# A change to a kernel

A Trainium2 kernel in raw Bass. Each change is traced through the code before it is run; then its result is given, and at the end why.

## The inputs

From the reference program:

~~~python
kernel_name = 'mk_adaln_d1_jaxref_r8_88c12a'
_drawn_inputs = setup_inputs
def setup_inputs(seed: int=0):
    np.random.seed(seed)
    _w = jnp.asarray
    def _L0_attn_setup():
        import math
        import jax, jax.numpy as jnp
        import numpy as np
        B, T, D = (2, 256, 256)
        NH, NKV = (32, 8)
        HD = D // NH
        key = jax.random.key(seed)
        kx, kq, kk, kv, ko = jax.random.split(key, 5)
        s = 1.0 / math.sqrt(D)
        return {'x': jax.random.normal(kx, (B, T, D), dtype=jnp.float32), 'wq': jax.random.normal(kq, (D, NH * HD), dtype=jnp.float32) * s, 'wk': jax.random.normal(kk, (D, NKV * HD), dtype=jnp.float32) * s, 'wv': jax.random.normal(kv, (D, NKV * HD), dtype=jnp.float32) * s, 'wo': jax.random.normal(ko, (NH * HD, D), dtype=jnp.float32) * s}
    _L0_attn_in = _L0_attn_setup()
    def _L0_ffn_setup():
        import jax, jax.numpy as jnp
        import numpy as np
        TOP_K = 4
        key = jax.random.key(seed)
        ks = jax.random.split(key, 8)
        B, S, D, E, H, HS = (2, 256, 256, 16, 128, 512)
        scaled = lambda k, shape, fan: jax.random.normal(k, shape, jnp.float32) * fan ** (-0.5)
        return {'x': jax.random.normal(ks[0], (B, S, D), jnp.float32), 'w_router': scaled(ks[1], (D, E), D), 'we1': scaled(ks[2], (E, D, H), D), 'we3': scaled(ks[3], (E, D, H), D), 'we2': scaled(ks[4], (E, H, D), H), 'ws1': scaled(ks[5], (D, HS), D), 'ws3': scaled(ks[6], (D, HS), D), 'ws2': scaled(ks[7], (HS, D), HS)}
    _L0_ffn_in = _L0_ffn_setup()
    _L0_c = _w((lambda *s: np.random.randn(*s).astype(np.float32) * 0.05)(2, 256))
    _L0_wmod = _w((lambda *s: np.random.randn(*s).astype(np.float32) * 0.05)(256, 6 * 256) * 256 ** (-0.5))
    _d = {'L0_attn_x': _L0_attn_in['x'], 'L0_attn_wq': _L0_attn_in['wq'], 'L0_attn_wk': _L0_attn_in['wk'], 'L0_attn_wv': _L0_attn_in['wv'], 'L0_attn_wo': _L0_attn_in['wo'], 'L0_ffn_w_router': _L0_ffn_in['w_router'], 'L0_ffn_we1': _L0_ffn_in['we1'], 'L0_ffn_we3': _L0_ffn_in['we3'], 'L0_ffn_we2': _L0_ffn_in['we2'], 'L0_ffn_ws1': _L0_ffn_in['ws1'], 'L0_ffn_ws3': _L0_ffn_in['ws3'], 'L0_ffn_ws2': _L0_ffn_in['ws2'], 'L0_c': _L0_c, 'L0_wmod': _L0_wmod}
    _x0 = _d['L0_attn_x']
    _d['L0_attn_x'] = jax.random.normal(jax.random.fold_in(jax.random.key(seed), 1), (2, 1024, 256), dtype=_x0.dtype)
    del _x0
    return _d
def setup_inputs(seed=0):
    import zlib
    import numpy as np
    out = dict(_drawn_inputs(seed))
    spreads = {}
    factors = {}
    for name, (base, spread) in spreads.items():
        noise = np.random.default_rng([zlib.crc32(name.encode()), seed]).standard_normal(out[name].shape)
        drawn = base * np.exp(spread * noise) if base else spread * noise
        out[name] = jnp.asarray(drawn.astype(out[name].dtype))
    for name, factor in factors.items():
        out[name] = (out[name] * factor).astype(out[name].dtype)
    return out
~~~

## The kernel

This version passes the check below. Parts that the changes do not touch are left out, as marked.

~~~python
from contextlib import ExitStack
import concourse.bass as bass
from concourse import mybir
F32 = mybir.dt.float32
F32R = mybir.dt.float32r
BF16 = mybir.dt.bfloat16
U32 = mybir.dt.uint32
ALU = mybir.AluOpType
ACT = mybir.ActivationFunctionType
AX = mybir.AxisListType
P = 128
B, T, D = 2, 1024, 256
NH, NKV, HD = 32, 8, 8
REP = NH // NKV
DC = D // P
TT = 512
TJ = TT // P
NT = B * T // P
GROUPS = B * NKV
TC = T // P
E, H, HS, TOPK = 16, 128, 512, 4
NE = E + HS // H
NEARLY = 4
NLATE = NE - NEARLY
WCOLS = DC * 2 * H + D
W13 = DC * 2 * H
EPS = 1e-5
SCALE = HD ** -0.5
LEAST = -3.0e38
MASKED = -1.0e30
PROD = 4 * HD
STACK = PROD + 2
STEPS = [(0, c, c * P) for c in range(TC // 2)] + [(1, c, max(0, c - TC // 2) * P) for c in range(TC)]
NSTEP = len(STEPS)
def max_units():
    units = []
    for i in range(TC):
        n, key, part = i + 1, 0, 0
        while n >= 4:
            units += [(i, h, 1, key, 4 * P, part) for h in range(REP)]
            n, key, part = n - 4, key + 4 * P, part + 1
        if n >= 2:
            units += [(i, h, 2, key, 2 * P, part) for h in (0, 2)]
            n, key, part = n - 2, key + 2 * P, part + 1
        if n:
            units += [(i, 0, 4, key, P, part)]
    return units
UNITS = max_units()
NU = len(UNITS)
PARTS = 1 + max(u[5] for u in UNITS)
NB = 3
PER_STEP = NU // NSTEP
AHEAD = 2 * PER_STEP
LAG = 2
assert NU % NB == 0 and NU % NSTEP == 0 and NSTEP % (LAG + 1) == 0 and PER_STEP == 3
class Chain:
    def __init__(self, eng, sem, start):
        self.eng, self.sem, self.count, self.start = eng, sem, 0, start
    def link(self, ins):
        self.count += 1
        ins.then_inc(self.sem, 1)
        self.eng.wait_ge(self.sem, self.start + self.count)
def block_kernel(nc, x_in, wq_in, wk_in, wv_in, wo_in, wr_in, we1_in, we3_in, we2_in,
                 ws1_in, ws3_in, ws2_in, c_in, wmod_in, out):
    q_dram = nc.dram_tensor("q_parts", (2, GROUPS * REP * HD, T), F32, kind="Internal").ap()
    k_dram = nc.dram_tensor("k_parts", (2, GROUPS * HD, T), F32, kind="Internal").ap()
    y_dram = nc.dram_tensor("y_sums", (GROUPS, P, T), F32, kind="Internal").ap()
    r_dram = nc.dram_tensor("row_reciprocals", (B, NH, T), F32, kind="Internal").ap()
    x_view = x_in.rearrange("b (n p) d -> p (b n) d", p=P)
    out_view = out.rearrange("b (n p) d -> p (b n) d", p=P)
    whole = ExitStack()
    with whole:
        def sb(stack, name, shape, dt):
            return stack.enter_context(nc.sbuf_tensor(name, shape, dt))
        def sem(name):
            return whole.enter_context(nc.semaphore(name))
        psum = whole.enter_context(nc.psum_tensor("psum", [P, 8, 512], F32))
        bank = [psum[:, i, :] for i in range(8)]
        x_sb = sb(whole, "x_sb", [P, NT, D], F32)
        w_hi = sb(whole, "w_hi", [P, NEARLY, WCOLS], F32R)
        w_lo = sb(whole, "w_lo", [P, NEARLY, WCOLS], F32R)
        gate = sb(whole, "gate", [P, 2, B, D], F32)
        modc = sb(whole, "modc", [P, B, 2, DC, 2], F32)
        ident = sb(whole, "ident", [P, P], F32)
        ident_b = sb(whole, "ident_b", [P, P], BF16)
        wo_sb = sb(whole, "wo_sb", [P, DC, D], F32)
        wr_sb = sb(whole, "wr_sb", [P, DC, E], F32)
        stats = sb(whole, "stats", [P, NT, 6], F32)
        mv = sb(whole, "mv", [P, NT, 2], F32)
        sd = sb(whole, "sd", [P, NT], F32)
        rstd = sb(whole, "rstd", [P, NT], F32)
        def settled(eng):
            eng.sem_inc(passed, 1)
        passed = sem("passed")
        def moments(dve, link, tile):
            settled(dve)
            for j in range(TJ):
                ins = dve.bn_stats(stats[:, tile + j, :], x_sb[:, tile + j, :])
            link(ins)
        def deviations(dve, link, sqrt_ready, sqrt_done):
            settled(dve)
            for j in range(NT):
                ins = dve.bn_aggr(mv[:, j, :], stats[:, j, :])
            link(ins)
            dve.tensor_scalar(sd[:, :], mv[:, :, 1], EPS, None, ALU.add).then_inc(sqrt_ready, 1)
            dve.wait_ge(sqrt_done, 1)
            link(dve.reciprocal(rstd[:, :], sd[:, :]))
        def normalise(dve, tile, xn):
            for j in range(TJ):
                ins = dve.tensor_scalar(xn[:, j, :], x_sb[:, tile + j, :], mv[:, tile + j, 0:1],
                                        rstd[:, bass.ds(tile + j, 1)], ALU.subtract, ALU.mult)
            return ins
        attn = ExitStack()
        qa, qb = [[sb(attn, f"{n}{k}", [P, REP, T], F32R) for k in range(2)] for n in ("qa", "qb")]
        ka, kb = [[sb(attn, f"{n}{k}", [P, T], F32R) for k in range(2)] for n in ("ka", "kb")]
        v_all = sb(attn, "v_all", [P, GROUPS, TC, HD], F32)
        pro = ExitStack()
        wq_sb = sb(pro, "wq_sb", [P, DC, NH * HD], F32)
        wk_sb = sb(pro, "wk_sb", [P, DC, NKV * HD], F32)
        wv_sb = sb(pro, "wv_sb", [P, DC, NKV * HD], F32)
        wmod_sb = sb(pro, "wmod_sb", [P, DC, 6 * D], F32)
        c_sb = sb(pro, "c_sb", [P, DC, B], F32)
        c_rep = sb(pro, "c_rep", [P, DC, B, P], F32)
        g_sign = sb(pro, "g_sign", [P, 2, B, D], F32)
        g_size = sb(pro, "g_size", [P, 2, B, D], F32)
        xn = sb(pro, "xn", [P, 2, TJ, D], F32)
        h_t = sb(pro, "h_t", [P, 2, DC, TT], F32)
        k_parts = sb(pro, "k_parts_sb", [NKV * HD, 2, 2, TT], F32)
        q_parts = [w[:].rearrange("p e n -> p (e n)")[:, 0:2 * DC * TT].rearrange("p (a m t) -> p a m t", a=2, m=DC)
                   for w in (w_hi, w_lo)]
        c_in_s, wmod_s, wqkv_s = sem("c_loaded"), sem("wmod_loaded"), sem("wqkv_loaded")
        x_s = [sem(f"x_loaded_{k}") for k in range(2 * B)]
        consts_s, c_silu, c_repd = sem("consts_ready"), sem("c_silu"), sem("c_repeated")
        modc_mm, gate_mm, mod_done = sem("modc_mm"), sem("gate_mm"), sem("mod_done")
        d1 = sem("dve_chain1")
        var1, sqrt1, xn1 = sem("var1_ready"), sem("sqrt1_done"), sem("xn1_ready")
        xt_full, ht_ready = sem("xt_full"), sem("ht_ready")
        q_full, k_full, v_full = sem("q_full"), sem("k_full"), sem("v_full")
        hi_done, lo_done, v_done = sem("qk_high_done"), sem("qk_low_done"), sem("v_done")
        qk_out = [sem(f"qk_out_{k}") for k in range(2)]
        OUTS1 = 16 * (2 * DC + 2)
        zeros_s = sem("stacks_zeroed")
        MODCOLS = [1, 0, 4, 3]
        QKV = DC + 1
        with nc.Block() as block:
            @block.sync
            def _(sp):
                sp.dma_start(c_sb[:, :, 0], c_in[0, :].rearrange("(c p) -> p c", p=P),
                             allow_slow_non_contiguous=True).then_inc(c_in_s, 16)
                sp.dma_start(c_sb[:, :, 1], c_in[1, :].rearrange("(c p) -> p c", p=P),
                             allow_slow_non_contiguous=True).then_inc(c_in_s, 16)
                for q in range(4):
                    sp.dma_start(x_sb[:, q * TJ:(q + 1) * TJ, :], x_view[:, q * TJ:(q + 1) * TJ, :]).then_inc(x_s[q], 16)
                sp.dma_start(wq_sb[:], wq_in.rearrange("(c p) n -> p c n", p=P)).then_inc(wqkv_s, 16)
                sp.dma_start(wk_sb[:], wk_in.rearrange("(c p) n -> p c n", p=P)).then_inc(wqkv_s, 16)
                sp.dma_start(wv_sb[:], wv_in.rearrange("(c p) n -> p c n", p=P)).then_inc(wqkv_s, 16)
                sp.dma_start(wo_sb[:], wo_in.rearrange("(c p) n -> p c n", p=P)).then_inc(wqkv_s, 16)
# ... lines 158 to 174 left out
            def _(pool):
                pool.dma_start(wmod_sb[:], wmod_in.rearrange("(c p) n -> p c n", p=P)).then_inc(wmod_s, 16)
                pool.memset(ident[:], 0.0).then_inc(consts_s, 1)
                pool.memset(ident_b[:], 0.0).then_inc(consts_s, 1)
                pool.wait_ge(consts_s, 2)
                for m in (ident, ident_b):
                    pool.affine_select(out=m[:, :], in_=m[:, :], compare_op=ALU.not_equal, fill=1.0, base=0,
                                       pattern=[[-1, P]], channel_multiplier=1).then_inc(consts_s, 1)
                for tile in ka + kb + qa + qb:
                    pool.memset(tile[:].bitcast(F32), 0.0).then_inc(zeros_s, 1)
# ... lines 185 to 251 left out
                last.then_inc(gate_mm, 1)
            @block.vector
            def _(dve):
                dve.sem_inc(v_done, 1)
                dve.sem_inc(lo_done, QKV)
                chain = Chain(dve, d1, 0)
                for q in range(2 * B):
                    dve.wait_ge(x_s[q], 16)
                    moments(dve, chain.link, q * TJ)
                dve.wait_ge(c_silu, 1)
                dve.tensor_copy(c_rep[:], c_sb[:].unsqueeze(3).to_broadcast([P, DC, B, P])).then_inc(c_repd, 1)
                deviations(dve, chain.link, var1, sqrt1)
                dve.wait_ge(modc_mm, 1)
                for norm in range(2):
                    cols = bank[5][:, 8 * norm:8 * norm + 8].rearrange("p (k c b) -> p b c k", k=2, c=DC)
                    ins = dve.tensor_copy(modc[:, :, norm, :, :], cols)
                chain.link(ins)
                dve.tensor_scalar(modc[:, :, :, :, 0], modc[:, :, :, :, 0], 1.0, None, ALU.add).then_inc(mod_done, 1)
                dve.wait_ge(mod_done, 1)
                with dve.Fori(0, B) as b:
                    for half in range(2):
                        normalise(dve, b * TC + half * TJ, xn[:, half]).then_inc(xn1, 1)
                    for half in range(2):
                        n = 2 * b + half + 1
                        for c in range(DC):
                            dve.wait_ge(xt_full, DC * (n - 1) + c + 1)
                            dve.tensor_scalar(h_t[:, half, c, :], bank[6 * half + c][:], modc[:, b, 0, c, 0:1],
                                              modc[:, b, 0, c, 1:2], ALU.mult, ALU.add).then_inc(ht_ready, 1)
                    for half in range(2):
                        n = 2 * b + half + 1
                        for m in range(DC):
                            dve.wait_ge(hi_done, QKV * (n - 1) + m + 1)
                            dve.tensor_tensor(out=q_parts[half][:, 1, m, :], in0=bank[2 + m][:],
                                              in1=q_parts[half][:, 0, m, :].bitcast(F32), op=ALU.subtract).then_inc(lo_done, 1)
                        dve.wait_ge(hi_done, QKV * n)
                        dve.tensor_tensor(out=k_parts[:, half, 1, :].bitcast(F32R), in0=bank[4][0:NKV * HD, :],
                                          in1=k_parts[:, half, 0, :], op=ALU.subtract).then_inc(lo_done, 1)
                        dve.wait_ge(v_full, n)
                        dve.tensor_copy(v_all[:, bass.ds(b * NKV, NKV), half * TJ:(half + 1) * TJ, :]
                                        .rearrange("p g j d -> p j g d"),
                                        bank[5][:, 0:TJ * NKV * HD].rearrange("p (j g d) -> p j g d", j=TJ, g=NKV))\
                           .then_inc(v_done, 1)
                dve.wait_ge(gate_mm, 1)
                rows = psum[:, 6:8, :].rearrange("p g (b d) -> p g b d", b=B)
                dve.tensor_scalar(g_sign[:], rows, 0.0, 2.0, ALU.is_ge, ALU.mult)
                chain.link(dve.tensor_scalar(g_size[:], rows, -1.0, 0.25, ALU.mult, ALU.max))
                chain.link(dve.tensor_tensor(out=g_size[:], in0=g_size[:], in1=rows, op=ALU.max))
                for g in range(2):
                    ins = dve.scalar_tensor_tensor(out=gate[:, g, :, :], in0=g_sign[:, g, :, :], scalar=-1.0,
                                                   in1=g_size[:, g, :, :], op0=ALU.add, op1=ALU.mult)
                chain.link(ins)
                dve.tensor_scalar(gate[:, 1, :, :], gate[:, 1, :, :], 1.0 / (TOPK + 1), None, ALU.mult)
        pro.close()
        core = ExitStack()
        probs = sb(core, "probs", [P, LAG + 1, REP, TT], F32)
        v_aug = sb(core, "v_aug", [P, 2, TC, 32], F32)
        y_sb = sb(core, "y_sb", [P, 2, TT], F32)
        max_parts = sb(core, "max_parts", [P, REP, TC, PARTS], F32)
        neg_max = sb(core, "neg_max", [P, 2, REP * TC], F32)
        neg_max_f = sb(core, "neg_max_f", [P, REP * TC], F32)
        neg_max_t = sb(core, "neg_max_t", [2 * REP * TC, P], F32)
        w_raw = sb(core, "w_raw", [P, 2, WCOLS], F32)
        causal = sb(core, "causal", [P, P], BF16)
        ident4 = sb(core, "ident4", [P, REP, P], BF16)
        unit_bank, sum_bank = (4, 5, 6), 7
        qa_in, qb_in, raw_in = [[sem(f"{n}_{k}") for k in range(2)] for n in ("qa_loaded", "qb_loaded", "raw_loaded")]
        row_in, y_out = [[sem(f"{n}_{k}") for k in range(2)] for n in ("max_rows_loaded", "sums_out")]
        consts2, v_aug_s, parts_set = sem("consts2_ready"), sem("v_aug_ready"), sem("max_parts_set")
        unit_full, unit_free = sem("unit_full"), sem("unit_free")
        negm_done, negt_full, negt_done = sem("neg_max_done"), sem("neg_max_t_full"), sem("neg_max_t_done")
        st_full, p_full, p_masked, pv_done = sem("scores_full"), sem("probs_full"), sem("probs_masked"), sem("pv_done")
        y_done, hi2, lo2, d2 = sem("sums_copied"), sem("w_high_done"), sem("w_low_done"), sem("dve_chain2")
        LOADS = 16 * 8
        NDIAG = TC
        def wait_if(eng, s, value):
            if not isinstance(value, int) or value > 0:
                eng.wait_ge(s, value)
        def load_stacks(sp, group, q_tile, k_tile, par, loaded):
            for block8 in range(4):
                row = HD * block8
                q_rows = q_dram[block8 % 2, bass.ds(group * REP * HD, REP * HD), :]
                sp.dma_start(q_tile[par][row:row + HD].bitcast(F32), q_rows.rearrange("(h d) t -> d h t", h=REP))\
                  .then_inc(loaded[par], 16)
                sp.dma_start(k_tile[par][row:row + HD, :].bitcast(F32), k_dram[block8 // 2, bass.ds(group * HD, HD), :])\
                  .then_inc(loaded[par], 16)
        def load_expert(eng, raw, w1, w3, w2, loaded):
            cols = raw[:, 0:W13].rearrange("p (c w h) -> p c w h", c=DC, w=2)
            eng.dma_start(cols[:, :, 0, :], w1.rearrange("(c p) h -> p c h", p=P)).then_inc(loaded, 16)
            eng.dma_start(cols[:, :, 1, :], w3.rearrange("(c p) h -> p c h", p=P)).then_inc(loaded, 16)
            eng.dma_start(raw[:, W13:WCOLS], w2).then_inc(loaded, 16)
        def periods(eng, period):
            period(0, 0)
            period(0, 1)
            with eng.Fori(1, NEARLY // 2) as it:
                period(it, 0)
                period(it, 1)
            with eng.Fori(NEARLY // 2, GROUPS // 2 - 1) as it:
                period(it, 0, weights=False)
                period(it, 1, weights=False)
            period(GROUPS // 2 - 1, 0, last=1)
            period(GROUPS // 2 - 1, 1, last=2)
        def ahead(it, par, s, last):
            for u in range(PER_STEP * s + AHEAD, PER_STEP * (s + 1) + AHEAD):
                if u < NU and last < 2:
                    yield (it + par, 1 - par, u)
                elif u >= NU and last < 1:
                    yield (it + 1, par, u - NU)
        with nc.Block() as block:
            @block.sync
            def _(sp):
                def rows_in(it, par):
                    sp.wait_ge(negt_done, 2 * it + par + 1)
                    for part in range(2):
                        row = PROD + part
                        sp.dma_start(qb[par][row:row + 1].bitcast(F32),
                                     neg_max_t[part * REP * TC:(part + 1) * REP * TC, :]).then_inc(row_in[par], 16)
                def sums_out(group, half):
                    sp.wait_ge(y_done, 2 * group + half + 1)
                    sp.dma_start(y_dram[group, :, half * TT:(half + 1) * TT], y_sb[:, half, :]).then_inc(y_out[half], 16)
                def period(it, par, last=0, weights=True):
                    group = 2 * it + par
                    if last < 2:
                        wait_if(sp, st_full, 2 * NSTEP * group)
                        load_stacks(sp, group + 1, qb, kb, 1 - par, qb_in)
                    if last < 1:
                        sp.wait_ge(unit_full, NU * (group + 1))
                        load_stacks(sp, group + 2, qa, ka, par, qa_in)
                    if weights and last < 1:
                        wait_if(sp, lo2, group - 1)
                        load_expert(sp, w_raw[:, par, :], we1_in[group], we3_in[group], we2_in[group], raw_in[par])
                    if not (isinstance(group, int) and group == 0):
                        sums_out(group - 1, 1)
                    sums_out(group, 0)
                    if last < 2:
                        rows_in(it + par, 1 - par)
                load_stacks(sp, 0, qa, ka, 0, qa_in)
                load_stacks(sp, 0, qb, kb, 0, qb_in)
                load_stacks(sp, 1, qa, ka, 1, qa_in)
                rows_in(0, 0)
                periods(sp, period)
                sums_out(GROUPS - 1, 1)
                for k in range(2):
                    sp.wait_ge(y_out[k], 16 * GROUPS)
            @block.gpsimd
            def _(pool):
                pool.memset(causal[:], 0.0).then_inc(consts2, 1)
                pool.memset(ident4[:], 0.0).then_inc(consts2, 1)
                pool.memset(v_aug[:], 1.0).then_inc(consts2, 1)
                pool.wait_ge(consts2, 3)
                pool.affine_select(out=causal[:, :], in_=causal[:, :], compare_op=ALU.is_ge, fill=MASKED, base=0,
                                   pattern=[[1, P]], channel_multiplier=-1).then_inc(consts2, 1)
                pool.affine_select(out=ident4[:], in_=ident4[:], compare_op=ALU.not_equal, fill=1.0, base=0,
                                   pattern=[[0, REP], [-1, P]], channel_multiplier=1).then_inc(consts2, 1)
                def values(group, par):
                    pool.tensor_copy(v_aug[:, par, :, 0:HD], v_all[:, group, :, :]).then_inc(v_aug_s, 1)
                def period(it, par, last=0, weights=True):
                    group = 2 * it + par
                    for s, (half, c, off) in enumerate(STEPS):
                        if c >= half * (TC // 2):
                            pool.wait_ge(p_full, 2 * NSTEP * group + 2 * s + 2)
                            tile = probs[:, s % (LAG + 1), :, off:off + P]
                            settled(pool)
                            pool.affine_select(out=tile, in_=tile, compare_op=ALU.is_ge, fill=0.0, base=0,
                                               pattern=[[0, REP], [1, P]], channel_multiplier=-1).then_inc(p_masked, 1)
                        if s == 3 and last < 2:
                            wait_if(pool, pv_done, NSTEP * group)
                            values(group + 1, 1 - par)
                        if s == 4 and weights and last < 1:
                            pool.wait_ge(hi2, group + 1)
                            pool.tensor_tensor(out=w_lo[:, group, :], in0=w_raw[:, par, :],
                                               in1=w_hi[:, group, :].bitcast(F32), op=ALU.subtract).then_inc(lo2, 1)
                values(0, 0)
                periods(pool, period)
            @block.scalar
            def _(act):
                def turned(it, par):
                    group = 2 * it + par
                    act.wait_ge(negt_full, group + 1)
                    wait_if(act, row_in[1 - par], 32 * (it + par))
                    act.activation(neg_max_t[:], bank[unit_bank[0]][0:2 * REP * TC, 0:P], ACT.Copy).then_inc(negt_done, 1)
                def sums(group, half):
                    act.wait_ge(pv_done, NSTEP * group + (TC // 2, NSTEP)[half])
                    wait_if(act, y_out[half], 16 * group)
                    act.activation(y_sb[:, half, :], bank[sum_bank][:, :], ACT.Copy).then_inc(y_done, 1)
                def period(it, par, last=0, weights=True):
                    group = 2 * it + par
                    for s, (half, c, off) in enumerate(STEPS):
                        wait_if(act, pv_done, NSTEP * group + s - LAG)
                        for pair in range(2):
                            act.wait_ge(st_full, 2 * NSTEP * group + 2 * s + pair + 1)
                            act.activation(probs[:, s % (LAG + 1), 2 * pair:2 * pair + 2, off:TT],
                                           psum[:, 2 * pair:2 * pair + 2, off:TT], ACT.Exp, scale=SCALE).then_inc(p_full, 1)
                        if s == 1 and not (isinstance(group, int) and group == 0):
                            sums(group - 1, 1)
                        if s == 5:
                            sums(group, 0)
                        if s == 3 and weights and last < 1:
                            act.wait_ge(raw_in[par], 48 * (it + 1))
                            act.activation(w_hi[:, group, :], w_raw[:, par, :], ACT.Copy).then_inc(hi2, 1)
                        if s == NSTEP - 2 and last < 2:
                            turned(it + par, 1 - par)
                turned(0, 0)
                periods(act, period)
                sums(GROUPS - 1, 1)
            @block.tensor
            def _(pe):
                def unit(it, par, u):
                    i, h0, nh, key, w, _ = UNITS[u]
                    group, bk = 2 * it + par, bank[unit_bank[u % NB]]
                    if u == 0:
                        pe.wait_ge(qa_in[par], LOADS * (it + 1))
                    wait_if(pe, unit_free, NU * group + u - NB + 1)
                    if u == NB:
                        wait_if(pe, negt_done, group)
                    diag = key + w == (i + 1) * P
                    for k in range(nh):
                        last = pe.matmul(bk[:, k * w:(k + 1) * w], qa[par][:, h0 + k, i * P:(i + 1) * P],
                                         ka[par][:, key:key + w], start=(k == 0),
                                         stop=(k == nh - 1 and not diag), skip_group_check=True)
                    if diag:
                        last = pe.matmul(bk[:, 0:nh * w].rearrange("p (k w) -> p k w", k=nh)[:, :, w - P:w],
                                         causal[:], ident4[:, 0:nh, :], start=False, stop=True, skip_group_check=True)
                    last.then_inc(unit_full, 1)
                def turn(it, par, followed):
                    group = 2 * it + par
                    pe.wait_ge(negm_done, group + 1)
                    pe.wait_ge(unit_free, NU * (group + 1) + followed)
                    settled(pe)
                    pe.transpose(bank[unit_bank[0]][0:2 * REP * TC, 0:P],
                                 neg_max[:].rearrange("p a n -> p (a n)"), ident[:]).then_inc(negt_full, 1)
                def scores(it, par, s, pair):
                    half, c, off = STEPS[s]
                    group = 2 * it + par
                    if s == 0 and pair == 0:
                        pe.wait_ge(qb_in[par], LOADS * (it + 1))
                        pe.wait_ge(row_in[par], 32 * (it + 1))
                    wait_if(pe, p_full, 2 * NSTEP * group + 2 * s + pair - 1)
                    for h in (2 * pair, 2 * pair + 1):
                        last = pe.matmul(bank[h][:, off:TT], kb[par][:, c * P:(c + 1) * P],
                                         qb[par][:, h, half * TT + off:(half + 1) * TT],
                                         start=True, stop=True)
                    last.then_inc(st_full, 1)
                def product(it, par, s):
                    half, c, off = STEPS[s]
                    group = 2 * it + par
                    if s == 0:
                        pe.wait_ge(v_aug_s, group + 1)
                    if c == 0:
                        wait_if(pe, y_done, 2 * group + half)
                    pe.wait_ge(p_full, 2 * NSTEP * group + 2 * s + 2)
                    if c >= half * (TC // 2):
                        pe.wait_ge(p_masked, NDIAG * group + c + 1)
                    for h in range(REP):
                        last = pe.matmul(bank[sum_bank][32 * h:32 * h + 32, off:TT], v_aug[:, par, c, :],
                                         probs[:, s % (LAG + 1), h, off:TT], start=(c == 0),
                                         stop=(c == (TC // 2, TC)[half] - 1), skip_group_check=True)
                    last.then_inc(pv_done, 1)
                def period(it, par, last=0, weights=True):
                    for s in range(NSTEP):
                        units = list(ahead(it, par, s, last))
                        if s == NSTEP - 1 and last < 2:
                            turn(it + par, 1 - par, followed=1 if last == 0 else 0)
                        for k in range(PER_STEP):
                            if k < 2:
                                scores(it, par, s, k)
                            elif s >= LAG:
                                product(it, par, s - LAG)
                            elif par == 1:
                                product(it, 0, s - LAG + NSTEP)
                            elif not isinstance(it, int) or it > 0:
                                product(it - 1, 1, s - LAG + NSTEP)
                            if k < len(units):
                                unit(*units[k])
                pe.wait_ge(consts2, 5)
                pe.wait_ge(parts_set, 3)
                for u in range(NU):
                    unit(0, 0, u)
                for u in range(AHEAD):
                    if u == NB:
                        turn(0, 0, followed=1)
                    unit(0, 1, u)
                periods(pe, period)
                for s in range(NSTEP - LAG, NSTEP):
                    product(GROUPS // 2 - 1, 1, s)
            @block.vector
            def _(dve):
                def unit(it, par, u):
                    i, h0, nh, key, w, part = UNITS[u]
                    group = 2 * it + par
                    dve.wait_ge(unit_full, NU * group + u + 1)
                    dve.tensor_reduce(out=max_parts[:, h0:h0 + nh, i, part],
                                      in_=bank[unit_bank[u % NB]][:, 0:nh * w].rearrange("p (k w) -> p k w", k=nh),
                                      axis=AX.X, op=ALU.max).then_inc(unit_free, 1)
                    if u == NU - 1:
                        dve.wait_ge(unit_free, NU * (group + 1))
                        wait_if(dve, negm_done, group)
                        chain = Chain(dve, d2, 2 * group)
                        chain.link(dve.tensor_reduce(out=neg_max_f[:], in_=max_parts[:].rearrange("p h i a -> p (h i) a"),
                                                     axis=AX.X, op=ALU.max, negate=True))
                        wait_if(dve, negt_full, group)
                        chain.link(dve.tensor_copy(neg_max[:, 0, :].bitcast(F32R), neg_max_f[:]))
                        dve.tensor_tensor(out=neg_max[:, 1, :].bitcast(F32R), in0=neg_max_f[:], in1=neg_max[:, 0, :],
                                          op=ALU.subtract).then_inc(negm_done, 1)
                def period(it, par, last=0, weights=True):
                    for s in range(NSTEP):
                        for at in ahead(it, par, s, last):
                            unit(*at)
                dve.memset(max_parts[:], LEAST).then_inc(parts_set, 1)
                for par in range(2):
                    dve.memset(kb[par][PROD:STACK, :].bitcast(F32), 1.0).then_inc(parts_set, 1)
                dve.wait_ge(parts_set, 3)
                for u in range(NU):
                    unit(0, 0, u)
                for u in range(AHEAD):
                    unit(0, 1, u)
                periods(dve, period)
        core.close()
        attn.close()
        moe = ExitStack()
        h2_hi = sb(moe, "h2_hi", [P, DC, B * T], F32R)
        h2_lo = sb(moe, "h2_lo", [P, DC, B * T], F32R)
        CWR = 3 * E
        cw_t = sb(moe, "cw_t", [CWR, B * T], BF16)
        sel = sb(moe, "sel", [CWR, E, P], BF16)
        post = ExitStack()
        l_sb = sb(post, "l_sb", [P, B, T // 4], F32)
        y_t = sb(post, "y_t", [P, 2, DC, TT], F32)
        r_t = sb(post, "r_t", [P, 2, DC, TT], F32)
        att = sb(post, "att", [P, TJ, D], F32)
        xn2 = sb(post, "xn2", [P, 2, TJ, D], F32)
        h2 = sb(post, "h2", [P, 2, DC, TT], F32)
        iota16 = sb(post, "iota16", [P, E], F32)
        lg = sb(post, "lg", [P, NT, E], F32)
        lmax = sb(post, "lmax", [P, NT], F32)
        top = sb(post, "top", [P, NT, 8], F32)
        top_i = sb(post, "top_i", [P, NT, 8], U32)
        top_f = sb(post, "top_f", [P, NT, 8], F32)
        hit = sb(post, "hit", [P, NT, TOPK, E], F32)
        cw = sb(post, "cw", [P, NT, E], F32)
        cw_rest = sb(post, "cw_rest", [P, NT, E], F32)
        wsum = sb(post, "wsum", [P, NT], F32)
        cw_parts = sb(post, "cw_parts", [P, NT, 3, E], BF16)
        l_recip, r_out = sem("l_reciprocal"), sem("r_out")
        l_in = [sem(f"l_loaded_{b}") for b in range(B)]
        y_in = [sem(f"y_loaded_{k}") for k in range(2)]
        yn_done, att_full, att_done = sem("yn_done"), sem("att_full"), sem("att_gated")
        var2, sqrt2, xn2_done = sem("var2_ready"), sem("sqrt2_done"), sem("xn2_done")
        xt2_full, h2_done, h2_hi_s, h2_lo_s = sem("xt2_full"), sem("h2_done"), sem("h2_high_done"), sem("h2_low_done")
        lg_full, lg_ready, lg_exp, cwp_done = sem("logits_full"), sem("logits_ready"), sem("logits_exp"), sem("cw_parts_done")
        cwt_full, consts3, d3 = sem("cw_t_full"), sem("consts3_ready"), sem("dve_chain3")
        NLINK3 = 2
        lg_bank, cwt_bank = 4, (5, 6)
        with nc.Block() as block:
            @block.sync
            def _(sp):
                for b in range(B):
                    rows = y_dram[b * NKV:(b + 1) * NKV].rearrange("g (h r) (q t) -> g h r q t", r=32, q=4)
                    sp.dma_start(l_sb[:, b, :], rows[:, :, HD, :, :]).then_inc(l_in[b], 16)
                for b in range(B):
                    sp.wait_ge(l_recip, b + 1)
                    sp.dma_start(r_dram[b].rearrange("n (q t) -> (n q) t", q=4), l_sb[:, b, :]).then_inc(r_out, 16)
                sp.wait_ge(r_out, 16 * B)
                with sp.Fori(0, B) as b:
                    for half in range(2):
                        toks = slice(half * TT, (half + 1) * TT)
                        sp.wait_ge(att_full, 2 * b + half + 1)
                        for m in range(DC):
                            src = r_dram[b, 16 * m:16 * m + 16, toks].unsqueeze(1).to_broadcast([16, HD, TT])
                            sp.dma_start(r_t[:, half, m, :], src).then_inc(y_in[half], 16)
                            src = y_dram[bass.ds(b * NKV + 4 * m, 4), :, toks].rearrange("g (h r) t -> g h r t", r=32)
                            sp.dma_start(y_t[:, half, m, :], src[:, :, 0:HD, :]).then_inc(y_in[half], 16)
            @block.gpsimd
            def _(pool):
                pool.iota(iota16[:], pattern=[[1, E]], base=0, channel_multiplier=0,
                          allow_small_or_imprecise_dtypes=True).then_inc(consts3, 1)
# ... lines 627 to 697 left out
            def _(dve):
# ... lines 699 to 703 left out
                with dve.Fori(0, B) as b:
                    for half in range(2):
# ... lines 706 to 715 left out
                        moments(dve, chain.link, tile)
                        assert chain.count == NLINK3
                chain = Chain(dve, d3, NLINK3 * 2 * B)
                link = chain.link
# ... lines 720 to 773 left out
        def weights(e):
            return (w_hi[:, e, :], w_lo[:, e, :]) if e < NEARLY else (wl_hi[:, e - NEARLY, :], wl_lo[:, e - NEARLY, :])
        with nc.Block() as block:
            @block.sync
            def _(sp):
                for k in range(NLATE):
# ... lines 780 to 782 left out
                    if e < E:
                        load_expert(sp, wl_raw[:, k % 2, :], we1_in[e], we3_in[e], we2_in[e], wl_in[k % 2])
                    else:
                        cols = slice((e - E) * H, (e - E + 1) * H)
                        load_expert(sp, wl_raw[:, k % 2, :], ws1_in[:, cols], ws3_in[:, cols], ws2_in[cols, :], wl_in[k % 2])
# ... lines 788 to 792 left out
            def _(pool):
                for k in range(NLATE):
                    pool.wait_ge(wl_in[k % 2], 48 * (k // 2 + 1))
                    pool.tensor_copy(wl_hi[:, k, :], wl_raw[:, k % 2, :]).then_inc(wl_hi_s, 1)
                    pool.wait_ge(wl_hi_s, k + 1)
                    pool.tensor_tensor(out=wl_lo[:, k, :], in0=wl_raw[:, k % 2, :], in1=wl_hi[:, k, :].bitcast(F32),
                                       op=ALU.subtract).then_inc(wl_lo_s, 1)
            @block.scalar
            def _(act):
                with act.Fori(0, B * T // TT) as t:
                    def high(e):
                        if e < E:
                            act.wait_ge(cw_used, E * t + e + 1 + 2)
                        else:
                            act.wait_ge(mult_done, NE * t + e + 1 + 2)
                        act.wait_ge(down_done, NE * t + e - 1 + 2)
                        act.activation(g_hi[:, e % 2, :], mid[:, e % 2, :], ACT.Copy).then_inc(ghi_done, 1)
# ... lines 810 to 819 left out
            def _(pe):
                pe.sem_inc(down_done, 2)
                with pe.Fori(0, B * T // TT) as t:
                    at = t * TT
                    def up(e):
                        hi, lo = weights(e)
# ... lines 826 to 829 left out
                        for m in range(2):
                            n = 0
                            for w, h in ((hi, h2_hi), (lo, h2_hi), (hi, h2_lo)):
                                for c in range(DC):
                                    col = c * 2 * H + m * H
                                    last = pe.matmul(bank[2 * m + e % 2][:], w[:, col:col + H], h[:, c, bass.ds(at, TT)],
                                                     start=(n == 0), stop=(n == 5))
                                    n += 1
                        last.then_inc(up_full, 1)
                        if e < E:
                            pe.wait_ge(cw_used, E * t + e - 1 + 2)
                            settled(pe)
                            pe.matmul(bank[4 + e % 2][:], sel[:, e, :], cw_t[:, bass.ds(at, TT)], start=True, stop=True)\
                              .then_inc(cw_full, 1)
                    def down(e):
                        hi, lo = weights(e)
                        pe.wait_ge(glo_done, NE * t + e + 1 + 2)
                        if e == 0:
                            pe.wait_ge(y_read, t + 1)
                        for g, w in ((g_hi, hi), (g_lo, hi), (g_hi, lo)):
                            for j in range(TJ):
                                first = e == 0 and g is g_hi and w is hi and j % 2 == 0
                                last = pe.matmul(bank[6 + j // 2][:, (j % 2) * D:(j % 2 + 1) * D],
                                                 g[:, e % 2, j * P:(j + 1) * P], w[:, W13:WCOLS],
                                                 start=first, stop=(e == NE - 1 and w is lo), skip_group_check=True)
                        last.then_inc(down_done, 1)
                    for e in range(NE):
# ... lines 857 to 867 left out
                    def low(e):
                        dve.wait_ge(ghi_done, NE * t + e + 1)
                        dve.tensor_tensor(out=g_lo[:, e % 2, :], in0=mid[:, e % 2, :], in1=g_hi[:, e % 2, :].bitcast(F32),
                                          op=ALU.subtract).then_inc(glo_done, 1)
# ... lines 872 to 892 left out
_INS = ["L0_attn_x", "L0_attn_wq", "L0_attn_wk", "L0_attn_wv", "L0_attn_wo", "L0_ffn_w_router", "L0_ffn_we1",
        "L0_ffn_we3", "L0_ffn_we2", "L0_ffn_ws1", "L0_ffn_ws3", "L0_ffn_ws2", "L0_c", "L0_wmod"]
def kernel(**inputs):
# ... lines 896 to 901 left out
    for name in _INS:
        a = _np.ascontiguousarray(inputs[name])
        arrays[f"in_{name}_dram"] = a
        args.append(nc.dram_tensor(f"in_{name}_dram", a.shape, _mybir.dt.from_np(a.dtype), kind="ExternalInput").ap())
    args.append(nc.dram_tensor("out_0_dram", (B, T, D), _mybir.dt.float32, kind="ExternalOutput").ap())
# ... lines 907 to 910 left out
~~~

## The check

Each version is built for the chip and then run in the instruction-level simulator with its race detector on. The run must end, and the outputs must be finite and agree with the reference within bounds. A version can fail by a data race, a semaphore race, a deadlock, NaN or inf, wrong values, a read of memory that it has not written, or a refusal by the build. The simulator fills memory that was never written with NaN and refuses most reads of bytes that still belong to an earlier tile.

## Change 1, to the kernel above

~~~diff
--- before.py
+++ after.py
@@ -49,10 +49,11 @@
 NU = len(UNITS)
 PARTS = 1 + max(u[5] for u in UNITS)
 NB = 3
-PER_STEP = NU // NSTEP
-AHEAD = 2 * PER_STEP
+WITH = [4, 3, 2, 1, 4, 4, 4, 4, 4, 3, 2, 1]
+AHEAD = sum(WITH[9:])
+TURN = 10
 LAG = 2
-assert NU % NB == 0 and NU % NSTEP == 0 and NSTEP % (LAG + 1) == 0 and PER_STEP == 3
+assert sum(WITH) == NU and NU % NB == 0 and NSTEP % (LAG + 1) == 0
 class Chain:
     def __init__(self, eng, sem, start):
         self.eng, self.sem, self.count, self.start = eng, sem, 0, start
@@ -351,7 +352,7 @@
             period(GROUPS // 2 - 1, 0, last=1)
             period(GROUPS // 2 - 1, 1, last=2)
         def ahead(it, par, s, last):
-            for u in range(PER_STEP * s + AHEAD, PER_STEP * (s + 1) + AHEAD):
+            for u in range(sum(WITH[:s]) + AHEAD, sum(WITH[:s + 1]) + AHEAD):
                 if u < NU and last < 2:
                     yield (it + par, 1 - par, u)
                 elif u >= NU and last < 1:
@@ -448,7 +449,7 @@
                         if s == 3 and weights and last < 1:
                             act.wait_ge(raw_in[par], 48 * (it + 1))
                             act.activation(w_hi[:, group, :], w_raw[:, par, :], ACT.Copy).then_inc(hi2, 1)
-                        if s == NSTEP - 2 and last < 2:
+                        if s == 9 and last < 2:
                             turned(it + par, 1 - par)
                 turned(0, 0)
                 periods(act, period)
@@ -506,22 +507,30 @@
                                          probs[:, s % (LAG + 1), h, off:TT], start=(c == 0),
                                          stop=(c == (TC // 2, TC)[half] - 1), skip_group_check=True)
                     last.then_inc(pv_done, 1)
+                def products(it, par, s):
+                    if s >= LAG:
+                        product(it, par, s - LAG)
+                    elif par == 1:
+                        product(it, 0, s - LAG + NSTEP)
+                    elif not isinstance(it, int) or it > 0:
+                        product(it - 1, 1, s - LAG + NSTEP)
                 def period(it, par, last=0, weights=True):
                     for s in range(NSTEP):
                         units = list(ahead(it, par, s, last))
-                        if s == NSTEP - 1 and last < 2:
-                            turn(it + par, 1 - par, followed=1 if last == 0 else 0)
-                        for k in range(PER_STEP):
-                            if k < 2:
-                                scores(it, par, s, k)
-                            elif s >= LAG:
-                                product(it, par, s - LAG)
-                            elif par == 1:
-                                product(it, 0, s - LAG + NSTEP)
-                            elif not isinstance(it, int) or it > 0:
-                                product(it - 1, 1, s - LAG + NSTEP)
-                            if k < len(units):
-                                unit(*units[k])
+                        if s == TURN and last == 1:
+                            turn(it + par, 1 - par, followed=0)
+                        def some(n):
+                            for _ in range(min(n, len(units))):
+                                at = units.pop(0)
+                                if at[2] == NB:
+                                    turn(it + par, 1 - par, followed=1)
+                                unit(*at)
+                        scores(it, par, s, 0)
+                        some(1)
+                        scores(it, par, s, 1)
+                        some(1)
+                        products(it, par, s)
+                        some(2)
                 pe.wait_ge(consts2, 5)
                 pe.wait_ge(parts_set, 3)
                 for u in range(NU):
~~~

### Trace

1. The diff, hunk by hunk.
 - Constants: `PER_STEP` goes; `WITH`, `AHEAD = sum(WITH[9:])` and `TURN = 10` come in, and the assert changes.
 - `ahead`: the range of `u` now comes from prefix sums of `WITH`. It is used by PE and DVE, so it touches `unit_full`, `unit_free`, banks 4 to 6 and `max_parts`.
 - ACT: `turned` moves from after step 10 to after step 9. It touches `negt_full`, `row_in`, `negt_done`, `neg_max_t` and bank 4.
 - PE: `products` is a helper holding the old product branches. `period` issues scores 0, up to 1 unit, scores 1, up to 1 unit, products, up to 2 units. `turn` comes before the unit with `u == NB`, or at the start of step 10 when `last == 1`.

2. The counts. `UNITS` for i = 0..7 gives 1, 2, 3, 4, 5, 6, 7, 8, so `NU` = 36. `STEPS` has 4 + 8 = 12 entries. `WITH` sums to 10 + 20 + 6 = 36 and has 12 entries; `AHEAD` = 3+2+1 = 6, as before. The assert holds: 36 % 3 = 0 and 12 % 3 = 0. Every printed use of `PER_STEP` is replaced; the lines left out that could name it cannot be seen.

3. `ahead` by hand: s=0 gives u 6..9, s=1 10..12, s=2 13,14, s=3 15, s=4 16..19, s=5 20..23, s=6 24..27, s=7 28..31, s=8 32..35. Then s=9 gives 36..38 (units 0,1,2 of group g+2), s=10 gives units 3,4 and s=11 gives unit 5. The next period starts at 6, so the sequence has no gap or repeat. The prologue issues 36 units of group 0 and units 0..5 of group 1, which joins at 6.

4. Does PE issue every unit it lists? `some(1)`, `some(1)`, `some(2)` take at most four, and the largest entry of `WITH` is 4. `pop(0)` keeps the order. DVE runs the same list through `for at in ahead(it, par, s, last)`, so PE and DVE agree on order and bank `u % NB`. Nothing is left in `units`.

5. Where does `turn` fall? With `last == 0`, unit 3 arrives only at s=10, in the first `some(1)`. The call `turn(it + par, 1 - par, followed=1)` has group 2(it+par)+1-par = g+1, once per period. With `last == 1` the branch `u >= NU and last < 1` yields nothing and the remaining u are 6..35, so `at[2] == NB` never holds; the explicit `s == TURN and last == 1` supplies the single turn. With `last == 2` there is none. ACT runs `turned` for `last < 2`, so counts match: one transpose per group 1..15, plus the prologue for group 0.

6. Is bank 4 free for the transpose? In `last == 0`, `pe.wait_ge(unit_free, NU * (group + 1) + followed)` with group = g+1 is 36(g+2)+1, meaning all of g+1 and unit 0 of g+2 have been reduced. Unit 0 was the last user of bank 4; units 1 and 2 sit in banks 5 and 6. For `last == 1`, 36(g+2) covers unit 33, the last in bank 4. PSUM collisions, which the Trainium skill's PSUM page says the hardware does not arbitrate, are therefore excluded between PE and DVE here.

7. Is bank 4 free again for unit 3? `if u == NB: wait_if(pe, negt_done, group)` with group g+2 needs g+2 ACT copies, that is groups 0..g+1 turned. This puts the ACT read before the matmul. PE now stops here directly after the transpose, whereas formerly scores(11,0) came between. That opens a deadlock question.

8. Can ACT reach `turned` while PE stands at unit 3 in s=10? Offsets within group g: ACT step 9 needs `pv_done` 12g+7, so products 0..6. PE issued product 6 at s=8. Its exps need `st_full` for scores (9,0) and (9,1), both issued by PE at s=9. Then `turned` waits `negt_full` ≥ g+2, produced by the transpose that PE issues before unit 3. Before it PE needs only scores(10,0), whose wait is `p_full` 24g+19, met by ACT's first exp of step 9. No PE instruction before the turn needs step 10 of ACT.

9. The other wait in `turned`: `row_in[1 - par]` with arguments (it+par, 1-par) is `row_in[par]` ≥ 32(it+1), the rows of the current group g. scores(0,0) of g already waited for that. First trip, it=0, par=0: `row_in[0]` ≥ 32, from `rows_in(0, 0)` ahead of `periods`. It also orders the overwriting of `neg_max_t` behind the DMAs that read it.

10. After unit 3 PE does scores(10,1), needing `p_full` 24g+20, done by ACT before `turned`. Product 8 needs `p_full` 24g+18 and `p_masked` 8g+5, which Pool gives after step 8's exps. ACT step 10 then needs `pv_done` 12g+8: product 7, issued by PE at s=9 ahead of the turn. The cycle closes nowhere. For `last == 1` the turn precedes scores(10,0), and ACT step 9 still has all its scores.

11. Does DVE supply `negm_done` g+2 in time? Unit 35 of g+1 is issued at PE s=8. DVE then waits `unit_free` 36(g+2) on its own increments, the chain links, and `negt_full` ≥ g+1, which the turn of group g gave in the previous period. Afterwards it reduces unit 0 of g+2. Writing `neg_max` before the old transpose had read it is barred by that `negt_full` wait. `neg_max_f`'s link ends the reading of `max_parts` before unit 0 overwrites it.

12. Units 0..2 of g+2 now start at s=9. Are their stacks loaded? `qa_in[par]` ≥ 128(it+2) comes from SP's load in period g, behind `unit_full` ≥ 36(g+1) and `st_full` ≥ 24g. All units of g were issued at s=8 of period g-1, and scores of g-1 end there too, so SP is not waiting on anything after PE's s=9. The same `unit_full` wait protects `qa[par]` and `ka[par]` against being overwritten early.

13. SP's `rows_in` for g+1 waits `negt_done` g+2 after `sums_out(group, 0)`, which needs ACT's `sums` at s=5. That precedes step 9. scores(0,0) of g+1 then finds its `row_in`. The target `qb[1-par]` was last read by scores of g-1, behind the `st_full` wait.

14. Middle and last trips: in `Fori` the unit argument `it + 1` and group expressions have the same form as before. For it=7, par=0 (`last=1`) units 6..35 of group 15 and the turn of 15 are issued; par=1 issues neither. Product ordering inside each step is unchanged: the helper copies the branches, with it=0, par=0 skipping the products of a group before 0. The semaphores that the moved instructions wait on keep one incrementing engine each; `passed` is never waited on in the printed lines.

15. Weighing: arithmetic values and operands are unchanged; only the schedule moves. The riskiest access is unit 3 writing bank 4 immediately after the transpose, closed by `wait_if(pe, negt_done, group)`, with ACT's `if s == 9` able to serve it from step 9 alone. No fault was found on the printed lines, so a pass is the forecast.

Verdict before the run: it passes the check (chance of passing: 92 in 100).

### Result

The version passed the check.

## Why change 1 passed

A near version deadlocked:

~~~text
DeadlockException: Deadlock detected!
simulate(): machine quiescent with 30 timeline(s) still parked — deadlock:
  core 0 I-1070: parked on SemWait { wait: SyncWait { sync_type: semaphore, id: 148, ant_name: Some("probs_full"), wait_mode: sem_ge_imm, wait_value: Some(22), wait_reg: None }, receive_overhead_ns: 8 }
  core 0 I-1392: parked on SemWait { wait: SyncWait { sync_type: semaphore, id: 147, ant_name: Some("scores_full"), wait_mode: sem_ge_imm, wait_value: Some(22), wait_reg: None }, receive_overhead_ns: 8 }
[cut]
~~~

From that version to this one:

~~~diff
--- before.py
+++ after.py
@@ -450,5 +450,5 @@
                             act.wait_ge(raw_in[par], 48 * (it + 1))
                             act.activation(w_hi[:, group, :], w_raw[:, par, :], ACT.Copy).then_inc(hi2, 1)
-                        if s == 10 and last < 2:
+                        if s == 9 and last < 2:
                             turned(it + par, 1 - par)
                 turned(0, 0)
~~~

The easiest place to break is PE step 10 with `last == 0`. There PE issues `scores(it, par, s, 0)`, then `some(1)` pops unit 3 of group g+2. It turns group g+1 and stops at `wait_if(pe, negt_done, group)`, which needs g+2. Only after that comes `scores(it, par, s, 1)`.

`negt_done` is raised by ACT in `turned`. Under `if s == 9`, ACT gets there with scores through step 9 and products through 6, all issued before the turn, so PE is released.

Under `if s == 10`, ACT must first finish both exps of step 10, and the second waits `st_full` for 24g+22: the scores that PE holds behind unit 3. For g = 0 that is the message's `scores_full` 22, so I-1392 is likely that ACT exp. `probs_full` 22 in I-1070 is then likely Pool waiting to mask step 10. PE's own wait, `negt_done` 2 for group 2, would be in the cut part. The deciding rule, that each engine serves its waits in program order, is read from the code; the message agrees.

On a chip. No chip run of this version is shown, and a pass in the simulator leaves that open.

The trace in hindsight. The forecast was right. Steps 7 and 8 decided it: step 7 saw that "PE now stops here directly after the transpose", and step 8 showed that ACT's step 9 needs only `pv_done` 12g+7 and scores through step 9. Recounted, 36 units, `AHEAD` 6, unit 3 at step 10, `p_full` 24g+19 and `row_in` 32(it+1) all hold. One phrase in step 12 is loose: the scores of g-1 end in period g-1, but at s=11, not at s=8; its conclusion stands, since both still come before period g. Step 2 left open whether unseen lines name `PER_STEP`; the clean build and run settle that.

To carry over. When a unit that waits for another engine's copy is moved between two issues of scores, list what that engine must finish before the copy, and check that none of it is issued after the wait.
